# A change to a kernel

A Trainium2 kernel in raw Bass. Each change is traced through the code before it is run; then its result is given, and at the end why.

## The inputs

From the reference program:

~~~python
kernel_name = 'mk_flamingo_gated_d2_seqx_r8_d25e2c'
~~~

The reference program's inputs, by name, type and shape:

~~~text
x: float32 [8, 128, 256]
ctx_2048: float32 [8, 128, 256]
g_xattn: float32 [2]
g_ffn: float32 [2]
L0_xattn_ssm_kernel: float32 [16, 256]
L0_xattn_D: float32 [16]
L0_ffn_w_gate: float32 [256, 64]
L0_ffn_w_shared_up: float32 [256, 128]
L0_ffn_w_shared_down: float32 [64, 256]
L0_ffn_w_up: float32 [64, 256, 64]
L0_ffn_w_down: float32 [64, 32, 256]
L1_xattn_time_decay: float32 [256]
L1_xattn_time_first: float32 [256]
L1_ffn_gate_weight: float32 [8, 256]
L1_ffn_w_gate: float32 [8, 176, 256]
L1_ffn_w_up: float32 [8, 176, 256]
L1_ffn_w_down: float32 [8, 256, 176]
L1_ffn_w_shared_gate: float32 [352, 256]
L1_ffn_w_shared_up: float32 [352, 256]
L1_ffn_w_shared_down: float32 [256, 352]
~~~

## The kernel

This version passes the check below. Parts that the changes do not touch are left out, as marked.

~~~python
from contextlib import ExitStack
import concourse.bass as bass
from concourse import mybir
F32 = mybir.dt.float32
F32R = mybir.dt.float32r
BF16 = mybir.dt.bfloat16
U32 = mybir.dt.uint32
I32 = mybir.dt.int32
ALU = mybir.AluOpType
ACT = mybir.ActivationFunctionType
AX = mybir.AxisListType
P = 128
B, R, C = 8, 128, 256
NT = C // P
# ... lines 15 to 20 left out
CF = 352
KT = (CF + P - 1) // P
CP = KT * P
E0, H0, TOP0, CAP0, HS0 = 64, 32, 6, 128, 64
ES0 = E0 + HS0 // H0
CH0 = ES0 * H0 // CF
CE0 = CF // H0
UW0 = CH0 * 2 * CF
NK0 = CH0 * KT
E1, H1, TOP1, HS1 = 8, 176, 2, 352
CH1 = (E1 * H1 + HS1) // CF
UW1 = CH1 * 2 * CF
NK1 = CH1 * KT
# ... lines 34 to 43 stand in the diff
Y0 = 4
S_D, S_GATE, S_TD, S_FS = 0, HEADS, HEADS + 4, HEADS + 4 + NT
S_WG0 = S_FS + NT
S_WG1 = S_WG0 + NT * E0
SMALL = S_WG1 + NT * E1
def build(nc, small_d, x, ctx_t, ctx_rev, conv_pad, w0, w1, out):
    es = ExitStack()
    with es:
        def sb(name, shape, dt=F32, stack=es):
            return stack.enter_context(nc.sbuf_tensor(name, shape, dt))
        def pb(name, shape):
            return es.enter_context(nc.psum_tensor(name, shape, F32))
        def sem(name):
            return es.enter_context(nc.semaphore(name))
# ... lines 58 to 62 left out
        wg0 = small[:, S_WG0:S_WG1].rearrange("p (t e) -> p t e", t=NT)
        wg1 = small[:, S_WG1:SMALL].rearrange("p (t e) -> p t e", t=NT)
# ... lines 65 to 71 stand in the diff
        iota0 = sb("iota0", [P, E0])
        nhalf = sb("nhalf", [P, B])
        gt = sb("gt", [P, 4])
# ... lines 75 to 79 left out
        c1 = sb("c1", [P, NT])
# ... lines 81 to 85 left out
        xn = sb("xn", [P, C])
# ... lines 87 to 98 left out
        cr = sb("cr", [P, NT, B, R], stack=a_stage)
        qn = oc[:].rearrange("p t b r -> p (t b r)").rearrange("p (b c) -> p b c", b=B)
        stage0 = sb("stage0", [P, SL, PC0], stack=a_stage)
        a_stage.close()
        w1u_hi = sb("w1u_hi", [P, NT * UW1], F32R)
        w1u_lo = sb("w1u_lo", [P, NT * UW1], F32R)
        ct = sb("ct", [P, NT, B, R])
# ... lines 106 to 113 stand in the diff
        sb_ = sb("sb_", [P, NT, R + 1])
# ... lines 115 to 121 stand in the diff
        sc = sb("sc", [P, E0])
        v8 = sb("v8", [P, 8])
        i8 = sb("i8", [P, 8], U32)
        f8 = sb("f8", [P, 8])
        mask = sb("mask", [P, E0])
        maskb = sb("maskb", [P, E0], BF16)
# ... lines 128 to 130 left out
        msc = sb("msc", [P, E0])
        g = sb("g", [P, 2, ES0])
        nmx = sb("nmx", [P, 1])
        bst2 = sb("bst2", [P, 6])
        mv2 = sb("mv2", [P, 2])
# ... lines 136 to 148 stand in the diff
        def up1(low, t, a, b):
# ... lines 150 to 158 stand in the diff
        stage0_in = [sem(f"stage0_in{i}") for i in range(SL)]
        stage1_in = [sem(f"stage1_in{i}") for i in range(SL)]
        memset_ok, const_ok, iota_ok = sem("memset_ok"), sem("const_ok"), sem("iota_ok")
        passed_dve = sem("passed_dve")
        setup_dve, setup_act = sem("setup_dve"), sem("setup_act")
        s0_hi, s0_lo = sem("s0_hi"), sem("s0_lo")
        s1_hi, s1_lo = sem("s1_hi"), sem("s1_lo")
        qstep, qvar_ok, qrstd_ok, qn_ok = sem("qstep"), sem("qvar_ok"), sem("qrstd_ok"), sem("qn_ok")
        qT_ps, qT_ok = sem("qT_ps"), sem("qT_ok")
        toep_ok, z_dve, z_pool = sem("toep_ok"), sem("z_dve"), sem("z_pool")
        conv_ps, oc_ok = sem("conv_ps"), sem("oc_ok")
        prod_ok = sem("prod_ok")
        oT_ps, x1_ok = sem("oT_ps"), sem("x1_ok")
        ln_step, var_ok, rstd_ok, xn_ok = sem("ln_step"), sem("var_ok"), sem("rstd_ok"), sem("xn_ok")
        xT_ps, xT_ok, xT_hi_ok, xT_lo_ok = sem("xT_ps"), sem("xT_ok"), sem("xT_hi_ok"), sem("xT_lo_ok")
        lg_ps, nmx_ok, exp_ok, route, mask_ok = sem("lg_ps"), sem("nmx_ok"), sem("exp_ok"), sem("route"), sem("mask_ok")
        pos_ps, g_ok, run_ok = sem("pos_ps"), sem("g_ok"), sem("run_ok")
        up_ps, sil_ok, av_ok, hw_ok = sem("up_ps"), sem("sil_ok"), sem("av_ok"), sem("hw_ok")
        hT_ps, hT_hi_ok, hT_lo_ok, down_ps = sem("hT_ps"), sem("hT_hi_ok"), sem("hT_lo_ok"), sem("down_ps")
        x2_ok, x4_ok, pad_ok, hpad_ok = sem("x2_ok"), sem("x4_ok"), sem("pad_ok"), sem("hpad_ok")
        ln2_step, var2_ok, rstd2_ok, xn2_ok = sem("ln2_step"), sem("var2_ok"), sem("rstd2_ok"), sem("xn2_ok")
        kT_ps, ek_ok, ev_ok, wk, pk = sem("kT_ps"), sem("ek_ok"), sem("ev_ok"), sem("wk"), sem("pk")
        y_ok, yT_ps, x3_ok = sem("y_ok"), sem("yT_ps"), sem("x3_ok")
        block = es.enter_context(nc.Block())
        def dyn(t, b):
            if isinstance(b, int):
# ... lines 185 to 191 left out
        def _(sp):
# ... lines 193 to 195 left out
            def pieces0(grp):
                for k in range(SL):
                    if grp > 0:
                        sp.wait_ge(s0_lo, SL * (grp - 1) + k + 1)
                    at = (grp * SL + k) * PC0
# ... lines 201 to 208 left out
            for hg in range(2, NHG):
                pieces0(hg - 1)
                sp.wait_ge(toep_in, 16 * (hg - 1))
                sp.wait_ge(conv_ps, BLK * (hg - 1))
                toeplitz(hg, toep_in)
# ... lines 214 to 232 stand in the diff
            sp.wait_ge(out_done, 16 * B)
        @block.gpsimd
        def _(pool):
# ... lines 236 to 271 left out
            for k in range(SL):
                low0(SL * (NHG - 1) + k, k)
            def rstd(n):
                pool.wait_ge(var_ok, n + 1)
                pool.tensor_tensor(rs[:], ve[:], nhalf[:, 0:1], ALU.pow).then_inc(rstd_ok, 1)
            def rstd2(b):
                pool.wait_ge(var2_ok, b + 1)
# ... lines 279 to 290 stand in the diff
                                   av[:].rearrange("p (e h) -> p e h", e=CE0), grp, ALU.mult)\
                    .then_inc(hw_ok, 1)
            def low_up1(m, k):
                pool.wait_ge(s1_hi, m + 1)
                at = bass.ds(m * PCU1, PCU1)
                pool.tensor_tensor(w1u_lo[:, at], stage1[:, k, 0:PCU1], w1u_hi[:, at].bitcast(F32),
                                   ALU.subtract).then_inc(s1_lo, 1)
            def own_terms(b):
# ... lines 299 to 356 stand in the diff
                    n = 2 * i + (k + 2 + B)
                    rstd(n)
                    xT_low(n, k)
        @block.scalar
        def _(act):
# ... lines 362 to 369 left out
            for b in range(B):
                act.wait_ge(qT_ps, b + 1)
                act.activation(qt[:, :, b, :], M[b % 4][:, 0:C].rearrange("p (t r) -> p t r", t=NT),
                               ACT.Copy).then_inc(qT_ok, 1)
            with act.Fori(0, NHG) as grp:
                for k in range(SL):
                    act.wait_ge(stage0_in[k], 16 * (grp + 1))
                    act.activation(w0_hi[:, bass.ds((grp * SL + k) * PC0, PC0)], stage0[:, k, :],
# ... lines 378 to 386 stand in the diff
            def exp1(b):
                act.wait_ge(nmx_ok, b + 1)
# ... lines 389 to 461 stand in the diff
                return pe.transpose(dst, src, ident[:])
            pe.wait_ge(const_ok, 5)
            def q_turn(b):
# ... lines 465 to 467 left out
                for t in range(NT):
                    mm = turn(M[b % 4][:, t * P:(t + 1) * P], qn[:, b, t * P:(t + 1) * P])
# ... lines 470 to 488 left out
            def o_turn(b):
                if b >= 4:
                    pe.wait_ge(x1_ok, b - 3)
                for t in range(NT):
                    mm = turn(M[b % 4][:, t * P:(t + 1) * P], oc[:, t, b, :])
                mm.then_inc(oT_ps, 1)
            for b in range(B):
                o_turn(b)
            def pre(n):
# ... lines 498 to 521 stand in the diff
                parts = [(xT_hi, t, low) for t in range(NT) for low in (0, 1)] + [(xT_lo, t, 0) for t in range(NT)]
                for i, (xp, t, low) in enumerate(parts):
                    for half in range(2):
                        a = (2 * c + half) * CF
                        mm = pe.matmul(U[upar][:, half, 0:CF], xp[:, xpar, t, :], w(low, t, a, a + CF),
                                       start=(i == 0), stop=(i == len(parts) - 1))
# ... lines 528 to 619 stand in the diff
                ins.then_inc(s, 1)
                dve.wait_ge(s, value)
# ... lines 622 to 687 left out
            def tile_of(b):
                return dyn(xs, b)
# ... lines 690 to 695 left out
            def normed(n, b):
                if not (isinstance(n, int) and n == 0):
                    dve.wait_ge(xT_ps, n)
                dve.wait_ge(rstd_ok, n + 1)
                dve.tensor_scalar(xn[:], tile_of(b), mv[:, 0:1], rs[:, 0:1], ALU.subtract, ALU.mult)\
                    .then_inc(xn_ok, 1)
# ... lines 702 to 731 left out
            def route0(b):
                at = RT0 * b
                dve.wait_ge(exp_ok, b + 1)
                after(dve.tensor_scalar(sc[:], es0[:], 1.0, None, ALU.add), route, at + 1)
                after(dve.reciprocal(sc[:], sc[:]), route, at + 2)
                best(TOP0, E0, at + 2)
            def chosen0(b):
                chosen(TOP0, E0, RT0 * b + 2)
                dve.tensor_copy(maskb[:], mask[:]).then_inc(mask_ok, 1)
            def scores0(b):
                at = RT0 * b + 7
                dve.tensor_tensor(msc[:], mask[:], sc[:], ALU.mult).then_inc(route, 1)
                dve.tensor_reduce(den[:], v8[:, 0:TOP0], AX.X, ALU.add).then_inc(route, 1)
                dve.wait_ge(route, at + 2)
                dve.reciprocal(rden[:], den[:]).then_inc(route, 1)
            def weights0(b, par):
                at = RT0 * b + 10
                dve.wait_ge(pos_ps, b + 1)
                if not (isinstance(b, int) and b == 0):
                    dve.wait_ge(hw_ok, CH0 * b - CH0 + 1)
                dve.wait_ge(route, at)
                after(dve.scalar_tensor_tensor(out=g[:, par, 0:E0], in0=PS, scalar=float(CAP0), in1=msc[:],
                                               op0=ALU.is_lt, op1=ALU.mult), route, at + 1)
                dve.tensor_scalar(g[:, par, 0:E0], g[:, par, 0:E0], rden[:, 0:1], None, ALU.mult).then_inc(g_ok, 1)
                dve.tensor_tensor(run[:], run[:], maskb[:], ALU.add).then_inc(run_ok, 1)
# ... lines 757 to 769 stand in the diff
                dve.wait_ge(route, at + 10)
                after(dve.reciprocal(rden[:], den[:]), route, at + 11)
                dve.tensor_scalar(g[:, par, 0:E1], msc[:, 0:E1], rden[:, 0:1], None, ALU.mult).then_inc(g_ok, 1)
            def act0(q, par):
                dve.wait_ge(sil_ok, q + 1)
                if not (isinstance(q, int) and q == 0):
                    dve.wait_ge(hw_ok, q)
                dve.tensor_tensor(av[:], sil[:], U[par][:, 1, 0:CF], ALU.mult).then_inc(av_ok, 1)
            def act1(q, c, par, gpar):
                dve.wait_ge(sil_ok, q + 1)
                dve.wait_ge(hT_ps, q - 1)
                if c < CH1 - 1:
                    for e in range(2):
                        a = e * H1
                        ins = dve.scalar_tensor_tensor(out=hw[:, par, a:a + H1], in0=sil[:, a:a + H1],
                                                       scalar=g[:, gpar, 2 * c + e:2 * c + e + 1],
                                                       in1=U[par][:, 1, a:a + H1], op0=ALU.mult, op1=ALU.mult)
# ... lines 787 to 795 stand in the diff
                                         in1=tile_of(b), op0=ALU.mult, op1=ALU.add).then_inc(done, 1)
            def stats2(b):
                dve.wait_ge(x2_ok, b + 1)
                dve.sem_inc(passed_dve, 1)
                after(dve.bn_stats(bst2[:], tile_of(b)), ln2_step, 2 * b + 1)
            def variance2(b):
                after(dve.bn_aggr(mv2[:], bst2[:]), ln2_step, 2 * b + 2)
                dve.tensor_scalar(ve2[:], mv2[:, 1:2], LN_EPS, None, ALU.add).then_inc(var2_ok, 1)
            def normed2(b):
                dve.wait_ge(rstd2_ok, b + 1)
                dve.tensor_scalar(xn2[:], tile_of(b), mv2[:, 0:1], rs2[:, 0:1], ALU.subtract, ALU.mult)\
                    .then_inc(xn2_ok, 1)
            def scan(b, dst, src, ready):
                dve.wait_ge(*ready)
                for t in range(NT):
                    dve.tensor_tensor_scan(dst[:, t, 1:R + 1], dc[:, t:t + 1].to_broadcast([P, R]),
                                           src[:, t, :], 0.0, ALU.mult, ALU.add).then_inc(wk, 1)
            def with_own(b, own, s, count):
                dve.wait_ge(pk, PK * b + count)
                for t in range(NT):
# ... lines 816 to 937 stand in the diff
           L1_ffn_gate_weight, L1_ffn_w_gate, L1_ffn_w_up, L1_ffn_w_down, L1_ffn_w_shared_gate,
           L1_ffn_w_shared_up, L1_ffn_w_shared_down):
# ... lines 940 to 959 left out
    up0, sh0 = np.asarray(L0_ffn_w_up), np.asarray(L0_ffn_w_shared_up)
# ... lines 961 to 967 left out
    down1 = np.concatenate([np.asarray(L1_ffn_w_down).transpose(0, 2, 1).reshape(-1, C),
                            np.asarray(L1_ffn_w_shared_down).T])
# ... lines 970 to 985 left out
~~~

## The check

Each version is built for the chip and then run in the instruction-level simulator with its race detector on. The run must end, and the outputs must be finite and agree with the reference within bounds. A version can fail by a data race, a semaphore race, a deadlock, NaN or inf, wrong values, a read of memory that it has not written, or a refusal by the build. The simulator fills memory that was never written with NaN and refuses most reads of bytes that still belong to an earlier tile.

## Change 1, to the kernel above

~~~diff
--- before.py
+++ after.py
@@ -34,10 +34,16 @@
 Q1 = CH0 * B
 SL = 4
 PC0 = (NT * UW0 + NK0 * C) // (NHG * SL)
-NU1 = 2 * B
-PCU1 = NT * UW1 // NU1
-ND1 = 2 * SL
-PCD1 = NK1 * C // ND1
+PCU1 = NT * UW1 // (SL * B)
+NU1 = SL * B
+PCD1 = C
+ND1 = NK1
+DPR = (UW0 // 2) // C
+DP0 = ND1 - 2 * KT
+LAG = 3
+Q_END = Q1 + CH1 * B
+PIECES0 = (1, 2, 4, 5)
+SPLITS0 = (0, 1, 3, 4)
 RT0, RT1 = 11, 11
 WK = 10
 PK = 4
@@ -65,7 +71,7 @@
         xs = sb("xs", [P, B, C])
         w0_hi = sb("w0_hi", [P, NT * UW0 + NK0 * C], F32R)
         w0_lo = sb("w0_lo", [P, NT * UW0 + NK0 * C], F32R)
-        stage1 = sb("stage1", [P, SL, max(PCU1, PCD1)])
+        stage1 = sb("stage1", [P, SL, PCD1])
         ident = sb("ident", [P, P])
         tri = sb("tri", [P, P], BF16)
         ones = sb("ones", [P, P], BF16)
@@ -106,8 +112,8 @@
         sil = sb("sil", [P, CF])
         av = sb("av", [P, CF])
         hw = sb("hw", [P, 2, CP])
-        hT_hi = sb("hT_hi", [P, CP], F32R)
-        hT_lo = sb("hT_lo", [P, CP], F32R)
+        hT_hi = sb("hT_hi", [P, 2, CP], F32R)
+        hT_lo = sb("hT_lo", [P, 2, CP], F32R)
         ek = sb("ek", [P, NT, R])
         ev = sb("ev", [P, NT, R])
         sa = sb("sa", [P, NT, R + 1])
@@ -115,7 +121,7 @@
         xn2 = sb("xn2", [P, C])
         yt = xn2[:, :].rearrange("p (t r) -> p t r", t=NT)
         eq = sb("eq", [P, TOP0, E0])
-        xT = sb("xT", [P, 2, NT, R])
+        xT = sb("xT", [P, NT, R])
         xT_hi = sb("xT_hi", [P, 2, NT, R], F32R)
         xT_lo = sb("xT_lo", [P, 2, NT, R], F32R)
         es0 = sb("es0", [P, E0])
@@ -136,13 +142,12 @@
         ve2 = sb("ve2", [P, 1])
         rs2 = sb("rs2", [P, 1])
         U = [pb(f"U{i}", [P, 2, 512]) for i in range(2)]
-        HT = pb("HT", [P, 512])
+        HT = [pb(f"HT{i}", [P, 512]) for i in range(2)]
         DN = pb("DN", [P, 512])
         M0 = pb("M0", [P, 512])
-        M1 = pb("M1", [P, 512])
         Y = [U[0][:, 0, :], U[0][:, 1, :], U[1][:, 0, :], U[1][:, 1, :]]
-        M = [M0, M1, HT, DN]
-        XT, LG, PS = M0[:, 0:C], M0[:, C:C + E0], M0[:, C + E0:C + 2 * E0]
+        M = [M0, HT[0], HT[1], DN]
+        TURN, LG, PS = M0[:, 0:C], M0[:, C:C + E0], M0[:, C + E0:C + 2 * E0]
         LG1 = M0[:, C:C + E1]
         def up0(low, t, a, b):
             return (w0_hi, w0_lo)[low][:, t * UW0 + a:t * UW0 + b]
@@ -150,9 +155,10 @@
             return (w1u_hi, w1u_lo)[low][:, t * UW1 + a:t * UW1 + b]
         def down0(low, k):
             return (w0_hi, w0_lo)[low][:, NT * UW0 + k * C:NT * UW0 + (k + 1) * C]
-        D1_AT = NK1 * C
+        def down1_at(k):
+            return (k // DPR) * UW0 + (k % DPR) * C
         def down1(low, k):
-            return w0_hi[:, low * D1_AT + k * C:low * D1_AT + (k + 1) * C]
+            return (w0_hi, w0_lo)[low][:, down1_at(k):down1_at(k) + C]
         ctx_in = [sem(f"ctx_in{i}") for i in range(NT)]
         x_in, small_in, ct_in, out_done = sem("x_in"), sem("small_in"), sem("ct_in"), sem("out_done")
         toep0_in, toep_in = sem("toep0_in"), sem("toep_in")
@@ -214,19 +220,18 @@
             pieces0(NHG - 1)
             sp.wait_ge(x1_ok, B)
             sp.wait_ge(s0_lo, NHG * SL)
-            def piece1(m, k, at, width):
+            def piece1(k, at, width):
                 sp.dma_start(stage1[:, k, 0:width], w1[:, bass.ds(at, width)]).then_inc(stage1_in[k], 16)
             for k in range(SL):
-                piece1(k, k, k * PCU1, PCU1)
+                piece1(k, k * PCU1, PCU1)
             sp.dma_start(ct[:], ctx_t).then_inc(ct_in, 16)
-            with sp.Fori(1, NU1 // SL) as i:
+            with sp.Fori(1, B) as i:
                 for k in range(SL):
                     sp.wait_ge(s1_lo, SL * i + (k + 1 - SL))
-                    piece1(k, k, (SL * i + k) * PCU1, PCU1)
-            with sp.Fori(NU1 // SL, (NU1 + ND1) // SL) as i:
-                for k in range(SL):
-                    sp.wait_ge(s1_lo, SL * i + (k + 1 - SL))
-                    piece1(k, k, (SL * i + k) * PCD1 + (NT * UW1 - NU1 * PCD1), PCD1)
+                    piece1(k, (SL * i + k) * PCU1, PCU1)
+            for m in range(ND1):
+                sp.wait_ge(s1_lo, NU1 + m + 1 - SL)
+                piece1(m % SL, NT * UW1 + m * PCD1, PCD1)
             with sp.Fori(0, B) as b:
                 sp.wait_ge(x4_ok, b + 1)
                 sp.dma_start(out[bass.ds(b, 1)].rearrange("b r c -> r (b c)"), dyn(xs, b)).then_inc(out_done, 16)
@@ -279,12 +284,11 @@
                 pool.tensor_tensor(rs2[:], ve2[:], nhalf[:, 0:1], ALU.pow).then_inc(rstd2_ok, 1)
             def xT_low(n, par):
                 pool.wait_ge(xT_hi_ok, n + 1)
-                pool.tensor_tensor(xT_lo[:, par], xT[:, par], xT_hi[:, par].bitcast(F32), ALU.subtract)\
+                pool.tensor_tensor(xT_lo[:, par], xT[:], xT_hi[:, par].bitcast(F32), ALU.subtract)\
                     .then_inc(xT_lo_ok, 1)
-            def weigh(b, c, par):
-                q = CH0 * b + c
+            def weigh(q, c, par):
                 pool.wait_ge(av_ok, q + 1)
-                if c >= 2 or not (isinstance(b, int) and b == 0):
+                if not (isinstance(q, int) and q < 2):
                     pool.wait_ge(hT_ps, q - 1)
                 grp = g[:, par, c * CE0:(c + 1) * CE0].unsqueeze(2).to_broadcast([P, CE0, H0])
                 pool.tensor_tensor(hw[:, c % 2, 0:CF].rearrange("p (e h) -> p e h", e=CE0),
@@ -299,58 +303,70 @@
                 pool.wait_ge(ct_in, 16)
                 pool.wait_ge(ek_ok, b + 1)
                 pool.tensor_tensor(ev[:], ek[:], ctx_of(b), ALU.mult).then_inc(ev_ok, 1)
-            def scaled_sums(b):
-                pool.wait_ge(wk, WK * b + 4)
-                for s in (sb_, sa):
-                    pool.tensor_tensor(s[:, :, 0:R], s[:, :, 0:R], c1[:].unsqueeze(2).to_broadcast([P, NT, R]),
-                                       ALU.mult).then_inc(pk, 1)
+            def scaled_sum(b, s, count):
+                pool.wait_ge(wk, WK * b + count)
+                pool.tensor_tensor(s[:, :, 0:R], s[:, :, 0:R], c1[:].unsqueeze(2).to_broadcast([P, NT, R]),
+                                   ALU.mult).then_inc(pk, 1)
             def divided(b):
                 pool.wait_ge(wk, WK * b + WK)
                 pool.tensor_tensor(yt, ev[:], ek[:], ALU.mult).then_inc(pk, 1)
                 pool.wait_ge(pk, PK * b + 3)
                 pool.sem_inc(pk, 1)
                 pool.tensor_copy(yt[:, :, 0:1], ctx_of(b)[:, :, 0:1]).then_inc(y_ok, 1)
-            def tile0(b, par, first):
-                pool.wait_ge(g_ok, b + 1)
-                weigh(b, 0, par)
-                rstd(b + 1)
-                weigh(b, 1, par)
-                if not first:
-                    rstd2(b - 1)
-                xT_low(b + 1, 1 - par)
-                weigh(b, 2, par)
-                low_up1(2 * b, 2 * par)
-                weigh(b, 3, par)
-                if not first:
-                    own_terms(b - 1)
-                weigh(b, 4, par)
-                if not first:
-                    scaled_sums(b - 1)
-                low_up1(2 * b + 1, 2 * par + 1)
-                weigh(b, 5, par)
-                if not first:
-                    divided(b - 1)
+            def low_down1(k):
+                pool.wait_ge(s1_hi, NU1 + k + 1)
+                at = down1_at(k)
+                pool.tensor_tensor(w0_lo[:, at:at + C], stage1[:, k % SL, :], w0_hi[:, at:at + C].bitcast(F32),
+                                   ALU.subtract).then_inc(s1_lo, 1)
+            def step0(b, par, first, last):
+                q = CH0 * b + LAG
+                downs = iter(range(DP0))
+                for k in range(CH0):
+                    c, tile_par = (k + LAG) % CH0, par if k < CH0 - LAG else 1 - par
+                    if k == 0:
+                        if not first:
+                            rstd2(b - 1)
+                        rstd(b + 1)
+                    if k == 1:
+                        xT_low(b + 1, 1 - par)
+                    if k == 3 and not first:
+                        scaled_sum(b - 1, sb_, 2)
+                    if k == 3 and not last:
+                        pool.wait_ge(g_ok, b + 2)
+                    if k == 5 and not first:
+                        divided(b - 1)
+                    if c >= LAG or not last:
+                        weigh(q + k, c, tile_par)
+                    if k == 2 and not first:
+                        own_terms(b - 1)
+                    if k == 3 and not first:
+                        scaled_sum(b - 1, sa, 4)
+                    if last:
+                        for m in range(2 if k < 3 else 1):
+                            low_down1(next(downs))
+                    elif k in PIECES0:
+                        j = PIECES0.index(k)
+                        low_up1(SL * b + (SL + j), j)
             rstd(0)
             xT_low(0, 0)
-            tile0(0, 0, True)
+            pool.wait_ge(g_ok, 1)
+            for c in range(LAG):
+                weigh(c, c, 0)
+            for j in range(SL):
+                low_up1(j, j)
+            step0(0, 0, True, False)
             with pool.Fori(0, (B - 2) // 2) as i:
                 for k in range(2):
-                    tile0(2 * i + (k + 1), 1 - k, False)
-            tile0(B - 1, 1, False)
-            def low_down1(k):
-                pool.wait_ge(s1_hi, NU1 + k + 1)
-                at = k * PCD1
-                pool.tensor_tensor(w0_hi[:, D1_AT + at:D1_AT + at + PCD1], stage1[:, k % SL, 0:PCD1],
-                                   w0_hi[:, at:at + PCD1].bitcast(F32), ALU.subtract).then_inc(s1_lo, 1)
-            for k in range(4):
+                    step0(2 * i + (k + 1), 1 - k, False, False)
+            step0(B - 1, 1, False, True)
+            rstd2(B - 1)
+            rstd(B + 1)
+            for k in range(DP0, ND1):
                 low_down1(k)
-            rstd(B + 1)
-            for k in range(4, ND1):
-                low_down1(k)
-            rstd2(B - 1)
             xT_low(B + 1, 1)
             own_terms(B - 1)
-            scaled_sums(B - 1)
+            scaled_sum(B - 1, sb_, 2)
+            scaled_sum(B - 1, sa, 4)
             divided(B - 1)
             with pool.Fori(0, (B - 2) // 2) as i:
                 for k in range(2):
@@ -378,9 +394,9 @@
                                    ACT.Copy).then_inc(s0_hi, 1)
             def turned(n, par):
                 act.wait_ge(xT_ps, n + 1)
-                act.activation(xT[:, par].rearrange("p t r -> p (t r)"), XT, ACT.Copy).then_inc(xT_ok, 1)
+                act.activation(xT[:].rearrange("p t r -> p (t r)"), TURN, ACT.Copy).then_inc(xT_ok, 1)
                 act.wait_ge(xT_ok, n + 1)
-                act.activation(xT_hi[:, par], xT[:, par], ACT.Copy).then_inc(xT_hi_ok, 1)
+                act.activation(xT_hi[:, par], xT[:], ACT.Copy).then_inc(xT_hi_ok, 1)
             def exp0(b):
                 act.wait_ge(lg_ps, b + 1)
                 act.activation(es0[:], LG, ACT.Exp, scale=-1.0).then_inc(exp_ok, 1)
@@ -389,73 +405,81 @@
                 act.activation(es0[:, 0:E1], LG1, ACT.Exp, bias=nmx[:, 0:1]).then_inc(exp_ok, 1)
             def ek_of(b):
                 act.wait_ge(kT_ps, b + 1)
-                act.activation(ek[:].rearrange("p t r -> p (t r)"), M1[:, 0:C], ACT.Exp).then_inc(ek_ok, 1)
+                act.activation(ek[:].rearrange("p t r -> p (t r)"), TURN, ACT.Exp).then_inc(ek_ok, 1)
             def silu(q, par, read):
                 act.wait_ge(up_ps, q + 1)
                 if not (isinstance(q, int) and q == 0):
                     act.wait_ge(read, q)
                 act.activation(sil[:], U[par][:, 0, 0:CF], ACT.Silu).then_inc(sil_ok, 1)
-            def high(q):
+            def high(q, par):
                 act.wait_ge(hT_ps, q + 1)
-                if not (isinstance(q, int) and q == 0):
-                    act.wait_ge(down_ps, q)
-                act.activation(hT_hi[:], HT[:, 0:CP], ACT.Copy).then_inc(hT_hi_ok, 1)
-            def split_piece(b, j, k, loads):
-                act.wait_ge(stage1_in[k], 16 * loads)
-                act.activation(w1u_hi[:, bass.ds((2 * b + j) * PCU1, PCU1)], stage1[:, k, 0:PCU1], ACT.Copy)\
+                if not (isinstance(q, int) and q < 2):
+                    act.wait_ge(down_ps, q - 1)
+                act.activation(hT_hi[:, par], HT[par][:, 0:CP], ACT.Copy).then_inc(hT_hi_ok, 1)
+            def split_up1(group, j):
+                act.wait_ge(stage1_in[j], 16 * (group + 1))
+                act.activation(w1u_hi[:, bass.ds((SL * group + j) * PCU1, PCU1)], stage1[:, j, 0:PCU1], ACT.Copy)\
                     .then_inc(s1_hi, 1)
-            def tile0(b, par, first, last, loads):
-                for c in range(CH0):
-                    q = CH0 * b + c
-                    silu(q, c % 2, av_ok)
-                    if not (first and c == 0):
-                        high(q - 1)
-                    if c == 0:
-                        split_piece(b, 0, 2 * par, loads)
-                    if c == 1:
+            def split_down1(k):
+                act.wait_ge(stage1_in[k % SL], 16 * (B + k // SL + 1))
+                act.activation(w0_hi[:, down1_at(k):down1_at(k) + C], stage1[:, k % SL, :], ACT.Copy)\
+                    .then_inc(s1_hi, 1)
+            def step0(b, par, first, last):
+                q = CH0 * b + LAG
+                downs = iter(range(DP0))
+                for k in range(CH0):
+                    silu(q + k, (k + LAG) % 2, hw_ok if last and k > CH0 - LAG else av_ok)
+                    high(q + (k - 2), (k + LAG) % 2)
+                    if k == 0:
                         turned(b + 1, 1 - par)
-                    if c == 2:
+                    if last:
+                        for m in range(2 if k < 3 else 1):
+                            split_down1(next(downs))
+                    elif k in SPLITS0:
+                        split_up1(b + 1, SPLITS0.index(k))
+                    if k == 1:
                         if last:
                             exp1(0)
                         else:
                             exp0(b + 1)
                         if not first:
                             ek_of(b - 1)
-                    if c == 4:
-                        split_piece(b, 1, 2 * par + 1, loads)
             turned(0, 0)
             exp0(0)
-            tile0(0, 0, True, False, 1)
+            for c in range(LAG):
+                silu(c, c % 2, av_ok)
+            high(0, 0)
+            for j in range(SL):
+                split_up1(0, j)
+            step0(0, 0, True, False)
             with act.Fori(0, (B - 2) // 2) as i:
                 for k in range(2):
-                    tile0(2 * i + (k + 1), 1 - k, False, False, i + (k + 1))
-            tile0(B - 1, 1, False, True, B // 2)
-            def split_down1(k):
-                act.wait_ge(stage1_in[k % SL], 16 * (NU1 // SL + k // SL + 1))
-                act.activation(w0_hi[:, k * PCD1:(k + 1) * PCD1], stage1[:, k % SL, 0:PCD1], ACT.Copy)\
-                    .then_inc(s1_hi, 1)
-            def tile1(b, par, first, last):
-                for c in range(CH1):
-                    q = CH1 * b + (Q1 + c)
-                    silu(q, (CH1 * par + c) % 2, av_ok if first and c == 0 else hw_ok)
-                    high(q - 1)
-                    if first and c < 2:
-                        for k in range(4 * c, 4 * c + 4):
-                            split_down1(k)
-                    if c == 1 and not last:
+                    step0(2 * i + (k + 1), 1 - k, False, False)
+            step0(B - 1, 1, False, True)
+            def step1(b, par, first, last):
+                q = CH1 * b + (Q1 + LAG)
+                for k in range(CH1 if not last else CH1 - LAG):
+                    upar = (CH1 * par + LAG + k) % 2
+                    silu(q + k, upar, hw_ok)
+                    high(q + (k - 2), upar)
+                    if k == 0 and not last:
                         turned(b + (B + 1), 1 - par)
-                    if c == 2:
+                    if first and k < 2:
+                        for m in range(DP0 + KT * k, DP0 + KT * (k + 1)):
+                            split_down1(m)
+                    if k == 1:
                         if not last:
                             exp1(b + 1)
                         if first:
                             ek_of(B - 1)
                 if last:
-                    high(q)
-            tile1(0, 0, True, False)
+                    high(Q_END - 2, (Q_END - 2) % 2)
+                    high(Q_END - 1, (Q_END - 1) % 2)
+            step1(0, 0, True, False)
             with act.Fori(0, (B - 2) // 2) as i:
                 for k in range(2):
-                    tile1(2 * i + (k + 1), 1 - k, False, False)
-            tile1(B - 1, 1, False, True)
+                    step1(2 * i + (k + 1), 1 - k, False, False)
+            step1(B - 1, 1, False, True)
         @block.tensor
         def _(pe):
             def turn(dst, src):
@@ -498,24 +522,24 @@
                 pe.wait_ge(xn_ok, n + 1)
                 if isinstance(n, int) and n == 0:
                     pe.wait_ge(x1_ok, B)
-                else:
-                    pe.wait_ge(g_ok, n)
                 for t in range(NT):
-                    mm = turn(XT[:, t * P:(t + 1) * P], xn[:, t * P:(t + 1) * P])
+                    mm = turn(TURN[:, t * P:(t + 1) * P], xn[:, t * P:(t + 1) * P])
                 mm.then_inc(xT_ps, 1)
-            def logits(n, par, w, dst):
+            def logits(n, w, dst):
                 pe.wait_ge(xT_ok, n + 1)
+                if not (isinstance(n, int) and n == 0):
+                    pe.wait_ge(exp_ok, n)
                 for t in range(NT):
-                    mm = pe.matmul(dst, xT[:, par, t, :], w[:, t, :], start=(t == 0), stop=(t == NT - 1))
+                    mm = pe.matmul(dst, xT[:, t, :], w[:, t, :], start=(t == 0), stop=(t == NT - 1))
                 mm.then_inc(lg_ps, 1)
             def places(b):
                 pe.wait_ge(mask_ok, b + 1)
                 pe.wait_ge(run_ok, b + 1)
                 pe.matmul(PS, tri[:], maskb[:], start=True, stop=False)
                 pe.matmul(PS, ones[:], run[:], start=False, stop=True).then_inc(pos_ps, 1)
-            def up(q, n, xpar, c, upar, w):
+            def up(q, n, xpar, c, upar, w, read):
                 if not (isinstance(q, int) and q < 2):
-                    pe.wait_ge(hw_ok, q - 1)
+                    pe.wait_ge(read, q - 1)
                 if c == 0:
                     pe.wait_ge(xT_hi_ok, n + 1)
                     pe.wait_ge(xT_lo_ok, n + 1)
@@ -528,92 +552,99 @@
                 mm.then_inc(up_ps, 1)
             def turn_h(q, par):
                 pe.wait_ge(hw_ok, q + 1)
-                if not (isinstance(q, int) and q == 0):
-                    pe.wait_ge(hT_lo_ok, q)
+                if not (isinstance(q, int) and q < 2):
+                    pe.wait_ge(hT_lo_ok, q - 1)
                 for k in range(KT):
-                    mm = turn(HT[:, k * P:(k + 1) * P], hw[:, par, k * P:(k + 1) * P])
+                    mm = turn(HT[par][:, k * P:(k + 1) * P], hw[:, par, k * P:(k + 1) * P])
                 mm.then_inc(hT_ps, 1)
-            def down(q, c, chunks, w, free):
+            def down(q, par, c, chunks, w, free=None):
                 pe.wait_ge(hT_lo_ok, q + 1)
                 if free:
                     pe.wait_ge(*free)
                 for k in range(KT):
                     for i, (h, low) in enumerate(((hT_hi, 0), (hT_hi, 1), (hT_lo, 0))):
-                        mm = pe.matmul(DN[:, 0:C], h[:, k * P:(k + 1) * P], w(low, c * KT + k),
+                        mm = pe.matmul(DN[:, 0:C], h[:, par, k * P:(k + 1) * P], w(low, c * KT + k),
                                        start=(c == 0 and k == 0 and i == 0),
                                        stop=(c == chunks - 1 and k == KT - 1 and i == 2))
                 mm.then_inc(down_ps, 1)
             def kT(b):
                 pe.wait_ge(xn2_ok, b + 1)
+                pe.wait_ge(xT_ok, b + 3)
                 for t in range(NT):
-                    mm = turn(M1[:, t * P:(t + 1) * P], xn2[:, t * P:(t + 1) * P])
+                    mm = turn(TURN[:, t * P:(t + 1) * P], xn2[:, t * P:(t + 1) * P])
                 mm.then_inc(kT_ps, 1)
             def yT(b):
                 pe.wait_ge(y_ok, b + 1)
                 for t in range(NT):
-                    mm = turn(M1[:, t * P:(t + 1) * P], yt[:, t, :])
+                    mm = turn(TURN[:, t * P:(t + 1) * P], yt[:, t, :])
                 mm.then_inc(yT_ps, 1)
-            def tile0(b, par, first, last):
-                for c in range(CH0):
-                    q = CH0 * b + c
-                    up(q, b, par, c, c % 2, up0)
-                    if first and c == 0:
-                        places(0)
-                    if c >= 2 or not first:
-                        at = (c - 2) % CH0
-                        down(q - 2, at, CH0, down0, (x2_ok, b) if at == 0 and not first else None)
-                    if c == 2 and not first:
-                        kT(b - 1)
-                    if c > 0 or not first:
-                        turn_h(q - 1, (c - 1) % 2)
-                    if c == 1:
+            def step0(b, par, first, last):
+                q = CH0 * b + LAG
+                for k in range(CH0):
+                    c = (k + LAG) % CH0
+                    if k < CH0 - LAG:
+                        up(q + k, b, par, c, c % 2, up0, av_ok)
+                    elif last:
+                        if c == 0:
+                            pe.wait_ge(s1_lo, NU1)
+                        up(q + k, b + 1, 1 - par, c, c % 2, up1, hw_ok if c >= 2 else av_ok)
+                    else:
+                        up(q + k, b + 1, 1 - par, c, c % 2, up0, av_ok)
+                    turn_h(q + (k - 2), c % 2)
+                    if k == 1:
+                        if not first:
+                            kT(b - 1)
+                        logits(b + 1, wg1 if last else wg0, LG1 if last else LG)
+                    down(q + (k - LAG), (c + 1) % 2, k, CH0, down0, (x2_ok, b) if k == 0 and not first else None)
+                    if k == 0:
                         pre(b + 1)
-                    if c == 2:
-                        logits(b + 1, 1 - par, wg1 if last else wg0, LG1 if last else LG)
-                    if c == CH0 - 1:
-                        if not last:
-                            places(b + 1)
-                        if not first:
-                            yT(b - 1)
+                    if k == CH0 - LAG and not last:
+                        places(b + 1)
+                if not first:
+                    yT(b - 1)
             pre(0)
-            logits(0, 0, wg0, LG)
+            logits(0, wg0, LG)
             pe.wait_ge(s0_lo, NHG * SL)
-            tile0(0, 0, True, False)
+            for c in range(LAG):
+                up(c, 0, 0, c, c % 2, up0, av_ok)
+                if c == 0:
+                    places(0)
+            turn_h(0, 0)
+            step0(0, 0, True, False)
             with pe.Fori(0, (B - 2) // 2) as i:
                 for k in range(2):
-                    tile0(2 * i + (k + 1), 1 - k, False, False)
-            tile0(B - 1, 1, False, True)
-            def tile1(b, par, first, last):
-                for c in range(CH1):
-                    q = CH1 * b + (Q1 + c)
-                    upar = (CH1 * par + c) % 2
-                    up(q, b + B, par, c, upar, up1)
-                    if c < 2 and first:
-                        down(q - 2, c + CH0 - 2, CH0, down0, None)
-                    else:
-                        if first and c == 2:
-                            pe.wait_ge(s1_lo, NU1 + ND1)
-                        at = (c - 2) % CH1
-                        down(q - 2, at, CH1, down1, None if at else (x2_ok, B) if first else (x4_ok, b))
-                    if first and c == 2:
-                        kT(B - 1)
-                    turn_h(q - 1, 1 - upar)
-                    if c == 1 and not last:
+                    step0(2 * i + (k + 1), 1 - k, False, False)
+            step0(B - 1, 1, False, True)
+            def step1(b, par, first, last):
+                q = CH1 * b + (Q1 + LAG)
+                for k in range(CH1 if not last else CH1 - LAG):
+                    c, own = (k + LAG) % CH1, k < CH1 - LAG
+                    upar = (CH1 * par + LAG + k) % 2
+                    up(q + k, b + (B if own else B + 1), par if own else 1 - par, c, upar, up1, hw_ok)
+                    turn_h(q + (k - 2), upar)
+                    if k == 1:
+                        if first:
+                            kT(B - 1)
+                        if not last:
+                            logits(b + (B + 1), wg1, LG1)
+                    if first:
+                        pe.wait_ge(s1_lo, NU1 + KT * (k + 1))
+                    down(q + (k - LAG), 1 - upar, k, CH1, down1,
+                         None if k else (x2_ok, B) if first else (x4_ok, b))
+                    if k == 0 and not last:
                         pre(b + (B + 1))
-                    if c == 2 and not last:
-                        logits(b + (B + 1), 1 - par, wg1, LG1)
-                    if first and c == CH1 - 1:
-                        yT(B - 1)
-                if last:
-                    down(q - 1, CH1 - 2, CH1, down1, None)
-                    turn_h(q, upar)
-                    down(q, CH1 - 1, CH1, down1, None)
-            pe.wait_ge(s1_lo, NU1)
-            tile1(0, 0, True, False)
+                if first:
+                    yT(B - 1)
+            step1(0, 0, True, False)
             with pe.Fori(0, (B - 2) // 2) as i:
                 for k in range(2):
-                    tile1(2 * i + (k + 1), 1 - k, False, False)
-            tile1(B - 1, 1, False, True)
+                    step1(2 * i + (k + 1), 1 - k, False, False)
+            step1(B - 1, 1, False, True)
+            for c in range(CH1 - LAG, CH1):
+                q = Q_END - CH1 + c
+                if c < CH1 - 1:
+                    turn_h(q + 1, (q + 1) % 2)
+                down(q, q % 2, c, CH1, down1)
         @block.vector
         def _(dve):
             def after(ins, s, value):
@@ -757,13 +788,15 @@
             def logit_max(b):
                 dve.wait_ge(lg_ps, b + (B + 1))
                 dve.tensor_reduce(nmx[:], LG1, AX.X, ALU.max, negate=True).then_inc(nmx_ok, 1)
-            def route1(b, par):
+            def route1(b):
                 at = RT1 * b + RT0 * B
                 dve.wait_ge(exp_ok, b + (B + 1))
                 after(dve.tensor_reduce(den[:], es0[:, 0:E1], AX.X, ALU.add), route, at + 1)
                 after(dve.reciprocal(rden[:], den[:]), route, at + 2)
                 after(dve.tensor_scalar(sc[:, 0:E1], es0[:, 0:E1], rden[:, 0:1], None, ALU.mult), route, at + 3)
                 best(TOP1, E1, at + 3)
+            def weights1(b, par):
+                at = RT1 * b + RT0 * B
                 chosen(TOP1, E1, at + 3)
                 dve.tensor_tensor(msc[:, 0:E1], mask[:, 0:E1], sc[:, 0:E1], ALU.mult).then_inc(route, 1)
                 dve.tensor_reduce(den[:], v8[:, 0:TOP1], AX.X, ALU.add).then_inc(route, 1)
@@ -787,9 +820,10 @@
                 else:
                     ins = dve.tensor_tensor(hw[:, par, 0:CF], sil[:], U[par][:, 1, 0:CF], ALU.mult)
                 ins.then_inc(hw_ok, 1)
-            def low(q):
+            def low(q, par):
                 dve.wait_ge(hT_hi_ok, q + 1)
-                dve.tensor_tensor(hT_lo[:], HT[:, 0:CP], hT_hi[:].bitcast(F32), ALU.subtract).then_inc(hT_lo_ok, 1)
+                dve.tensor_tensor(hT_lo[:, par], HT[par][:, 0:CP], hT_hi[:, par].bitcast(F32), ALU.subtract)\
+                    .then_inc(hT_lo_ok, 1)
             def add(q, b, gate, done):
                 dve.wait_ge(down_ps, q)
                 dve.scalar_tensor_tensor(out=tile_of(b), in0=DN[:, 0:C], scalar=gt[:, gate:gate + 1],
@@ -816,122 +850,138 @@
                     dve.scalar_tensor_tensor(out=own[:, t, :], in0=own[:, t, :], scalar=c2[:, t:t + 1],
                                              in1=s[:, t, 0:R], op0=ALU.mult, op1=ALU.add).then_inc(wk, 1)
             def inverse(b, t):
-                dve.wait_ge(wk, WK * b + 5 + t)
+                dve.wait_ge(wk, WK * b + 6)
                 dve.reciprocal(ek[:, t, :], ek[:, t, :]).then_inc(wk, 1)
             def add_y(b):
                 dve.wait_ge(yT_ps, b + 1)
-                dve.scalar_tensor_tensor(out=tile_of(b), in0=M1[:, 0:C], scalar=gt[:, 1:2],
+                dve.scalar_tensor_tensor(out=tile_of(b), in0=TURN, scalar=gt[:, 1:2],
                                          in1=tile_of(b), op0=ALU.mult, op1=ALU.add).then_inc(x3_ok, 1)
-            def tile0(b, par, first, last):
-                q = CH0 * b
+            def step0(b, par, first, last):
+                q = CH0 * b + LAG
+                def act_of(k):
+                    c = (k + LAG) % CH0
+                    if last and k >= CH0 - LAG:
+                        if c == 0:
+                            dve.wait_ge(g_ok, B + 1)
+                        act1(q + k, c, c % 2, 1 - par)
+                    else:
+                        act0(q + k, c % 2)
+                def low_of(k):
+                    low(q + (k - 2), (k + LAG) % 2)
+                if not first:
+                    stats2(b - 1)
+                    variance2(b - 1)
                 if last:
                     stats(B, 0, x3_ok, 1)
                 else:
                     stats(b + 1, b + 1, x1_ok, B)
-                act0(q, 0)
-                if last:
-                    normed(B, 0)
-                else:
-                    normed(b + 1, b + 1)
+                act_of(0)
                 if not first:
-                    low(q - 1)
-                act0(q + 1, 1)
-                if not first:
-                    add(q, b - 1, 2, x2_ok)
-                    stats2(b - 1)
-                low(q)
-                if not first:
-                    variance2(b - 1)
                     normed2(b - 1)
-                act0(q + 2, 0)
-                low(q + 1)
+                normed(b + 1, 0 if last else b + 1)
+                low_of(0)
+                act_of(1)
+                low_of(1)
                 if last:
                     logit_max(0)
-                act0(q + 3, 1)
+                    route1(0)
+                else:
+                    route0(b + 1)
+                act_of(2)
+                low_of(2)
+                if last:
+                    weights1(0, 1 - par)
+                else:
+                    chosen0(b + 1)
                 if not first:
                     scan(b - 1, sb_, ek, (ek_ok, b))
-                low(q + 2)
                 if not last:
-                    route0(b + 1)
-                else:
-                    route1(0, 1 - par)
+                    scores0(b + 1)
+                act_of(3)
                 if not first:
                     scan(b - 1, sa, ev, (ev_ok, b))
-                act0(q + 4, 0)
-                low(q + 3)
-                if not last:
-                    chosen0(b + 1)
+                low_of(3)
                 if not first:
                     with_own(b - 1, ek, sb_, 1)
+                if not last:
+                    weights0(b + 1, 1 - par)
+                act_of(4)
+                if not first:
                     inverse(b - 1, 0)
-                    with_own(b - 1, ev, sa, 2)
-                act0(q + 5, 1)
+                low_of(4)
                 if not first:
                     inverse(b - 1, 1)
-                if not last:
-                    scores0(b + 1)
-                low(q + 4)
-                if not last:
-                    weights0(b + 1, 1 - par)
+                    with_own(b - 1, ev, sa, 2)
+                act_of(5)
+                low_of(5)
+                add(q + LAG, b, 2, x2_ok)
                 if not first:
                     add_y(b - 1)
             route0(0)
             chosen0(0)
             scores0(0)
             weights0(0, 0)
-            tile0(0, 0, True, False)
+            for c in range(LAG):
+                act0(c, c % 2)
+            low(0, 0)
+            step0(0, 0, True, False)
             with dve.Fori(0, (B - 2) // 2) as i:
                 for k in range(2):
-                    tile0(2 * i + (k + 1), 1 - k, False, False)
-            tile0(B - 1, 1, False, True)
-            def tile1(b, par, first, last):
-                q = CH1 * b + Q1
+                    step0(2 * i + (k + 1), 1 - k, False, False)
+            step0(B - 1, 1, False, True)
+            def step1(b, par, first, last):
+                q = CH1 * b + (Q1 + LAG)
                 last_b = B - 1
+                def act_of(k):
+                    if k == CH1 - LAG:
+                        dve.wait_ge(g_ok, b + (B + 2))
+                    act1(q + k, (k + LAG) % CH1, (CH1 * par + LAG + k) % 2, par if k < CH1 - LAG else 1 - par)
+                def low_of(k):
+                    low(q + (k - 2), (CH1 * par + LAG + k) % 2)
+                if first:
+                    stats2(last_b)
+                    variance2(last_b)
                 if not last:
                     stats(b + (B + 1), b + 1, x3_ok, b + 2)
-                act1(q, 0, CH1 * par % 2, par)
+                act_of(0)
+                if first:
+                    normed2(last_b)
                 if not last:
                     normed(b + (B + 1), b + 1)
-                low(q - 1)
-                act1(q + 1, 1, (CH1 * par + 1) % 2, par)
-                if first:
-                    add(q, last_b, 2, x2_ok)
-                    stats2(last_b)
-                else:
-                    add(q, b - 1, 3, x4_ok)
-                low(q)
-                if first:
-                    variance2(last_b)
-                    normed2(last_b)
-                act1(q + 2, 2, (CH1 * par) % 2, par)
-                low(q + 1)
-                if not last:
-                    logit_max(b + 1)
-                act1(q + 3, 3, (CH1 * par + 1) % 2, par)
+                low_of(0)
+                act_of(1)
+                low_of(1)
+                if last:
+                    low_of(2)
+                    low_of(3)
+                    add(Q_END, b, 3, x4_ok)
+                    return
+                logit_max(b + 1)
+                route1(b + 1)
+                low_of(2)
+                weights1(b + 1, 1 - par)
+                act_of(2)
                 if first:
                     scan(last_b, sb_, ek, (ek_ok, B))
                     scan(last_b, sa, ev, (ev_ok, B))
-                low(q + 2)
-                if not last:
-                    route1(b + 1, 1 - par)
+                act_of(3)
+                low_of(3)
                 if first:
                     with_own(last_b, ek, sb_, 1)
                     inverse(last_b, 0)
-                    with_own(last_b, ev, sa, 2)
-                act1(q + 4, 4, (CH1 * par) % 2, par)
+                act_of(4)
+                low_of(4)
                 if first:
                     inverse(last_b, 1)
-                low(q + 3)
+                    with_own(last_b, ev, sa, 2)
+                add(q + 2, b, 3, x4_ok)
                 if first:
                     add_y(last_b)
-                if last:
-                    low(q + 4)
-                    add(q + CH1, b, 3, x4_ok)
-            tile1(0, 0, True, False)
+            step1(0, 0, True, False)
             with dve.Fori(0, (B - 2) // 2) as i:
                 for k in range(2):
-                    tile1(2 * i + (k + 1), 1 - k, False, False)
-            tile1(B - 1, 1, False, True)
+                    step1(2 * i + (k + 1), 1 - k, False, False)
+            step1(B - 1, 1, False, True)
 _SHAPE = (B, R, C)
 def kernel(x, ctx_2048, g_xattn, g_ffn, L0_xattn_ssm_kernel, L0_xattn_D, L0_ffn_w_gate, L0_ffn_w_shared_up,
            L0_ffn_w_shared_down, L0_ffn_w_up, L0_ffn_w_down, L1_xattn_time_decay, L1_xattn_time_first,
~~~

### Trace

1. The hunks in order.
   - Constants: layer 1 up pieces and down pieces, DPR, DP0, LAG, Q_END, the piece tables.
   - stage1 narrows to PCD1; hT_hi and hT_lo gain two slots; xT drops to one.
   - PSUM: HT becomes two banks, M1 goes, and TURN, LG and PS share M0.
   - down1 moves to columns of w0_hi/w0_lo (down1_at).
   - SP: stage1 loads on stage1_in and s1_lo.
   - Pool: tile0 becomes step0 with a lag of 3; weigh takes q; low_down1, scaled_sum.
   - ACT: turned, ek_of on TURN, high by parity, split_up1, split_down1, step0, step1.
   - PE: pre loses its g_ok wait; logits waits exp_ok; up takes a read semaphore; turn_h, down, kT, yT, step0 and step1 change.
   - DVE: route1 splits off weights1, low by parity, inverse waits +6, step0/step1 reordered.

2. Sizes. CH0=66*32/352=6, CH1=1760/352=5, KT=3, NK1=15, UW0=4224, UW1=3520, PCU1=7040/32=220, PCD1=256, DP0=9, Q1=48, Q_END=88. stage1 per slot goes from 480 to 256 fp32 (3584 bytes less over four slots), the two hT buffers add 3072 bytes, xT gives back 1024. SBUF shrinks. PSUM is U 4 + HT 2 + DN 1 + M0 1 = 8 banks, which fits.

3. Does down1 in w0 overwrite live weights? Rows 0..7 take columns 0..2047, rows 8..14 take 4224..6015. These lie in chunks 0..2 (2112 columns) of each t. In step0(7), ACT runs silu(45) first, which waits `up_ps, q + 1` = 46, so ups 42..44 are complete; the remaining up0 chunks 3..5 start at column 2112. Closed.

4. Stage1 slots. Down piece m waits s1_lo >= 32+m-3; split_down1(0) waits stage1_in[0] >= 16*9, the ninth load of slot 0. ACT splits 2,2,2,1,1,1 = 9, then 3+3 in step1; Pool matches with 9 and 6. PE waits 35, 38, ... 47 before its down1 chunks. No cycle appears.

5. M0 is now one bank for turns, logits and places. Could PE write it while ACT or DVE reads? The Trainium skill's PSUM page says two engines on one bank and quadrant collide even at disjoint columns. Middle step b:
   - pre(b+1) waits xn_ok b+2, and normed(b+1) follows weights0(b) and add_y(b-2) on the in-order DVE queue.
   - kT(b-1) waits xT_ok b+2, so turned's TURN read is over.
   - logits(b+1) follows; ACT takes exp0(b+1) (lg_ps b+2) before ek_of(b-1), so ek_of does not meet logits.
   - places(b+1) waits mask_ok from chosen0(b+1), which follows act_of(2), whose sil_ok comes from ACT k=2, after ek_of.
   - yT(b-1) waits y_ok, which needs wk +10, issued after weights0(b+1).
   All of these are ordered.

6. Single xT. turned(b+1) waits xT_ps b+2; PE had already passed logits(b) and up c=0 of tile b, which waited xT_lo_ok b+1. The readers are finished.

7. wk counts: scans 1..4, with_own ek 5,6, inverses 7,8, with_own ev 9,10. `inverse` waits 6, Pool's scaled sums wait 2 and 4, divided waits 10. They agree. yt over xn2 is guarded by kT_ps through ek, then by yT_ps.

8. hw_ok has two incrementing engines: Pool's weigh for q 0..47, DVE's act1 for q 48 on. What orders weigh(47) before act1(48)? In the old code Pool issued `weigh(b, 5, par)` and then `divided(b - 1)`; DVE ended tile0(7) with add_y(6), which waited for yT, hence y_ok, hence a point of Pool after weigh(47). Only then came act1(48).

9. In the new step0(7), q=45. Pool: k=0 weigh(45), k=1 weigh(46), k=2 weigh(47), then own_terms(6). DVE: act_of(2)=act0(47) raises av_ok to 48 and so lets weigh(47) begin; then low(45), weights1, scan(sb_), and act_of(3)=act1(48). The scan on ev_ok, which would follow weigh(47), is placed after act_of(3); add_y(6) is later still.

10. Waits of act1(48), one by one.
    - `g_ok, B + 1`: raised by DVE itself in weights1(0).
    - `hT_ps, q - 1` = 47: turn_h(46), which waits hw_ok >= 47, i.e. weigh(46) only.
    - `sil_ok, q + 1` = 49: silu(48) at k=3 has k > 3 false, so it waits av_ok 48 and up_ps 49.
    - up(48), c=0, waits av_ok 47, s1_lo 32, xT_hi_ok 9 and xT_lo_ok 9; xT_low(8) is Pool k=1, before weigh(46), and s1_lo 32 belongs to step 6.
    - ACT before silu(48) runs split_down1 up to m=5, whose load needs s1_lo 34, low_down1(1), Pool k=0.
    - DVE's scan(sb_) waits ek_ok 7 from ACT; rstd_ok and rstd2_ok come from Pool k=0; weights1 has only route waits around the hidden helper `chosen`, a DVE routine with the route counter.
    None reaches weigh(47).

11. Consequence in numbers: with hw_ok at 47, both weigh(47) and act1(48) may add the next one. PE's turn_h(47) at k=4 does `pe.wait_ge(hw_ok, q + 1)` = 48. If act1(48) arrives first, that wait passes while weigh(47) is still writing hw[:, 1], which turn_h(47) reads. The wait can thus be met by either of two unordered increments. ACT's silu(49) wait of 49 needs both, so it is sound; the wait of 48 is not.

12. Could another path on PE restore the order before turn_h(47)? PE issues up(49) on av_ok 48 and down(45) at k=3 on hT_lo_ok 46; neither depends on weigh(47). Nothing restores it.

13. Remaining places: hT_hi[par] reuse waits down_ps q-1 and HT[par] reuse waits hT_lo_ok q-1, both right for two slots. Layer 1 has act1 alone on hw_ok. x2_ok and x4_ok guards on DN hold at k=0.

14. Forecast: space, M0 and the weight overlay hold. The fault is at the layer handover: hw_ok passes from Pool to DVE without an order, and turn_h(47)'s wait for 48 can be met by the wrong increment. The semaphore fault comes first; the data race on hw[:, 1] is its result.

Verdict before the run: it fails with a semaphore race (chance of passing: 14 in 100).

### Result

The version failed with a semaphore race.

~~~text
SemaphoreRace: DVE (I-3954) increments semaphore 159:hw_ok from 48 to 49 and is not ordered after PE (I-2371)'s wait for it >= 48, which can be met by Pool (I-669) (incremented it to 48) and also by this update: on hardware the wait may pass after either.
~~~

## Trying a fix

Steps 9 to 11 found it: Pool (I-669) is weigh(47), raising hw_ok to 48; PE (I-2371) is turn_h(47)'s wait; DVE (I-3954) is act1(48), raising it to 49. The fix tried here orders act1(48) after weigh(47)'s increment: DVE waits for Q1 = 48 at the handover.

~~~diff
--- before.py
+++ after.py
@@ -864,4 +864,5 @@
                         if c == 0:
                             dve.wait_ge(g_ok, B + 1)
+                            dve.wait_ge(hw_ok, Q1)
                         act1(q + k, c, c % 2, 1 - par)
                     else:
~~~

Before act1(48) only Pool raises hw_ok, so 48 proves weigh(47) finished, and every later increment follows on DVE. No cycle appears: weigh(47) needs av_ok 48 from act0(47), already issued, and hT_ps 46 from turn_h(45), which needs nothing after act1(48). No space or count changes. What remains is a fault in layer 1 that the early stop hid; its slot, M0 and down1 waits recount correctly. Chance of passing: 84 in 100.

The patched version passed the check.

The run confirms that DVE's wait for 48 removes the race and brings no deadlock; the patched version was not run on a chip. It cures the fault, because DVE can raise `hw_ok` only after weigh(47) has finished. It gives up the overlap of act1(48) with the end of weigh(47). The printed code shows no second handover of `hw_ok` to mend, since layer 1 raises it on DVE alone.

## Why change 1 failed

For a wait for at least a count, an increment that it did not count, and that would be enough to meet it in place of one that it counted, must be ordered after the wait or after the increments that it counted; here it was ordered after neither. Before the change, `add_y` at the end of the last `tile0` supplied the second order.

A run on a chip could give wrong values: the code allows turn_h(47) to read `hw[:, 1]` while weigh(47) still writes it, and the Trainium skill's overview says engines synchronise only through semaphores (not run).

The trace in hindsight. The forecast was right. Steps 8 to 12 decided it: they follow each wait of act1(48) and find none that reaches weigh(47).

Step 3 is false only in counting chunk 3 among "the remaining up0 chunks 3..5"; its "ups 42..44 are complete" is true but says less than the wait proves. silu(45) waits for `up_ps` 46, so up(45), chunk 3, is complete too; chunks 4 and 5 remain and start at column 2816. The overlay stays closed.

Step 10 rests partly on left-out lines, the helper `chosen`; the message confirms that it supplies no order. The pass of the patched version shows that the check finds no fault in M0, the weight overlay or the space; whether it tests for two engines on one PSUM bank at disjoint columns is not shown here.

To carry over. When a reordering moves the point where one engine takes over a counting semaphore from another, check, for each wait that counts only the old producer's increments, that the new producer's first increment is ordered after that wait or after the increments that it counts. Where the wait counts the old producer's last increment, a wait of the new producer for the count before it does not show this.
